# A change to a kernel

A Trainium2 kernel in raw Bass. Each change is traced through the code before it is run; then its result is given, and at the end why.

## The inputs

The reference program's inputs, by name, type and shape:

~~~text
L0_attn_a_x: float32 [16, 256, 128]
L0_attn_a_w_in: float32 [384, 128]
L0_attn_a_b_in: float32 [384]
L0_attn_a_w_out: float32 [128, 128]
L0_attn_a_b_out: float32 [128]
L0_attn_b_W_x: float32 [128, 96]
L0_attn_b_W_dt: float32 [64, 128]
L0_attn_b_b_dt: float32 [128]
L0_attn_b_A_log: float32 [128, 16]
L0_attn_b_D: float32 [128]
L0_attn_b_W_out: float32 [128, 128]
L0_attn_b_b_out: float32 [128]
L0_ffn_gate_w: float32 [128, 8]
L0_ffn_w1: float32 [8, 128, 512]
L0_ffn_w2: float32 [8, 512, 128]
~~~

## The kernel

This version passes the check below. Parts that the changes do not touch are left out, as marked.

~~~python
from contextlib import ExitStack
import concourse.bass as bass
from concourse import mybir
P = 128
F32 = mybir.dt.float32
BF16 = mybir.dt.bfloat16
F32R = mybir.dt.float32r
U32 = mybir.dt.uint32
ALU = mybir.AluOpType
ACT = mybir.ActivationFunctionType
AX = mybir.AxisListType
LN_EPS = 1e-5
SCAN_EPS = 1e-12
class Progress:
    def __init__(self, sem, events):
        self.sem, self.events, self.told = sem, events, 0
    def at(self, event, b):
        return self.sem, b * len(self.events) + (self.events.index(event) + 1)
    def done(self, event):
        assert self.events[self.told % len(self.events)] == event, (event, self.events[self.told % len(self.events)])
        self.told += 1
        return self.sem, 1
def moe_hybrid_kernel(nc, x, wqkT, wvT, b_qk, b_v, woT, b_o, W_x, W_dt, b_dt, A_logT, D_skip, W_out, b_out2,
                      gate_w, w1, w2, out):
    NSEQ, L, D = x.shape
    T = L // P
    H = 16
    DH = D // H
    E, _, FF = w1.shape
    FC = FF // P
    R = W_dt.shape[0]
    N = A_logT.shape[0] // D
    SCALE = float(DH) ** -0.5
    assert D == P and T == 2 and FC == 4 and E == 8 and N == 16
    HALVES = 2 * E
    NSC = 3
    ROUNDS = H
    HG = 4
    LOW_COPY = (2, 1)
    CHUNKS = T * N * D // 512
# ... lines 41 to 43 left out
    with ctx:
        def sb(name, shape, dt=F32):
            return ctx.enter_context(nc.sbuf_tensor(name, shape, dt))
        def bank(name):
            return ctx.enter_context(nc.psum_tensor(name, [P, 512], F32))
        def sem(name):
            return ctx.enter_context(nc.semaphore(name))
        ident = sb("ident", [P, P])
# ... lines 52 to 57 stand in the diff
        ln_eps = sb("ln_eps", [P, 1])
        scan_eps = sb("scan_eps", [P, 1])
# ... lines 60 to 65 left out
        bo_s = sb("bo_s", [P, P])
# ... lines 67 to 69 left out
        Abc = sb("Abc", [P, N * D])
        D_s = sb("D_s", [P, P])
        wout_s = sb("wout_s", [P, P])
        bout_s = sb("bout_s", [P, P])
        gate_s = sb("gate_s", [P, E])
        w1_h = sb("w1_h", [P, E * FF], F32R)
        w1_l = sb("w1_l", [P, E * FF], F32R)
        w2_h = sb("w2_h", [P, E * FC * P], F32R)
        w2_l = sb("w2_l", [P, E * FC * P], F32R)
        xin = sb("xin", [P, T, P])
        x1 = sb("x1", [P, T, P])
        x2 = sb("x2", [P, T, P])
        x3 = sb("x3", [P, T, P])
# ... lines 83 to 89 left out
        qk = sb("qk", [P, HG, 2, L], F32R)
        v_s = sb("v_s", [P, T, P])
        nmx = sb("nmx", [P, T, H])
        Z = sb("Z", [P, T, H])
# ... lines 94 to 100 stand in the diff
        s_rs = sb("s_rs", [P, T])
        u_s = sb("u_s", [P, T, P])
# ... lines 103 to 119 stand in the diff
        p_rs = sb("p_rs", [P, T])
        p_xn = sb("p_xn", [P, T, P])
        p_xnT = sb("p_xnT", [P, L])
# ... lines 123 to 134 left out
        xsT_h = sb("xsT_h", [P, E, L], F32R)
        xsT_l = sb("xsT_l", [P, E, L], F32R)
# ... lines 137 to 150 stand in the diff
        rounds = range(ROUNDS)
# ... lines 152 to 168 left out
        attn_dve = Progress(sem("attn_dve"), ["st0", "stats0", "stats1", "xn0", "xn"] + in_halves("qk", "v", "max")
                            + ["rz", "attsum", "o", "x1"])
        attn_act = Progress(sem("attn_act"), ["ln", "rstd", "xnT"] + in_halves("qk", None, "exp", 1) + ["oT"])
# ... lines 172 to 183 stand in the diff
                                                           "diff", "sum", "rec", "w", "hot", "hotw", "comb"]
                                    + [f"xs{r}" for r in range(E // 2)])
            prep_act[ly] = Progress(sem(f"prep{ly}_act"), ["ln", "rstd", "xnT", "texp"] + [f"xs{r}" for r in range(E // 2)])
            prep_pe[ly] = Progress(sem(f"prep{ly}_pe"), ["xnT", "lg"] + [f"xs{r}" for r in range(E // 2)])
# ... lines 188 to 194 left out
        def has(b):
            return not isinstance(b, int) or 0 <= b < NSEQ
        def wait_latest(eng, *uses):
            for progress, event, b in uses:
                if has(b):
                    eng.wait_ge(*progress.at(event, b))
# ... lines 201 to 207 stand in the diff
                phase2(i)
# ... lines 209 to 214 left out
        last_round = [max(r for r in rounds if r % NSC == n) for n in range(NSC)]
        last_chunk = [max(k for k in chunks if k % NSC == n) for n in range(NSC)]
        def round_bank(r):
# ... lines 218 to 223 stand in the diff
        @block.sync
# ... lines 225 to 231 stand in the diff
                sp.dma_start(out_v[b], xo[:]).then_inc(s_out, 16)
            load_x(0)
            for dst, src in ((wqk_s, wqkT), (wv_s, wvT), (bqk_s, b_qk), (wo_s, woT)):
                sp.dma_start(dst[:], src).then_inc(w_attn, 16)
# ... lines 236 to 244 stand in the diff
            def phase2(i):
                if not isinstance(i, int) or i + 1 < NSEQ:
# ... lines 247 to 258 left out
        W_SCAN = 16 * 7
        @block.gpsimd
        def _(pool):
# ... lines 262 to 274 left out
            pool.affine_select(out=ident[:], in_=ident[:], compare_op=ALU.not_equal, fill=1.0, base=0,
                               pattern=[[-1, P]], channel_multiplier=1).then_inc(c_pool, 1)
            pool.affine_select(out=upto[:], in_=upto[:], compare_op=ALU.is_ge, fill=0.0, base=0,
                               pattern=[[1, P]], channel_multiplier=-1).then_inc(c_pool, 1)
            pool.affine_select(out=after[:], in_=after[:], compare_op=ALU.is_gt, fill=0.0, base=0,
# ... lines 280 to 306 stand in the diff
                    if ly == 2:
                        wait_latest(pool, (prep_pe[1], f"xs{E // 2 - 1}", b + 1), (prep_pe[2], f"xs{E // 2 - 1}", b - 1))
                    else:
                        wait_latest(pool, (prep_pe[2], f"xs{E // 2 - 1}", b - 2), (prep_pe[1], f"xs{E // 2 - 1}", b - 1))
                pool.tensor_tensor(xs[:, c], p_xn[:, c].unsqueeze(1).broadcast_to([P, E, P]),
                                   comb[:, c].unsqueeze(2).broadcast_to([P, E, P]),
                                   ALU.mult).then_inc(*prep_pool[ly].done(f"xs{c}"))
            def phase1(i):
# ... lines 315 to 347 stand in the diff
                act.wait_ge(*progress.at("ln", b))
                act.activation(rs[:], lv[:], ACT.Exp, scale=-0.5).then_inc(*progress.done("rstd"))
# ... lines 350 to 352 left out
            def attn_qk(b, g):
# ... lines 354 to 356 left out
                for n in range(2):
                    last = act.activation(qk[:, g, n, :], qk_bank(g)[:, n * L:(n + 1) * L], ACT.Identity, bias=bqk_m[:, g, n:n + 1],
                                          scale=copy_rows[:, LOW_COPY[n]:LOW_COPY[n] + 1])
                last.then_inc(*attn_act.done(f"qk{g}"))
            def attn_exp(b, r):
                act.wait_ge(*attn_dve.at(f"max{r}", b))
                for c in range(T):
                    last = act.activation(probs[:, r % NSC, c], sc[r % NSC][:, c * L:(c + 1) * L], ACT.Exp, bias=nmx[:, c, r:r + 1],
                                          accum_out=Z[:, c, r:r + 1])
                last.then_inc(*attn_act.done(f"exp{r}"))
            def attn_oT(b):
                act.wait_ge(*attn_pe.at("oT", b))
                act.activation(a_xnT[:], ma[:, 0:L], ACT.Copy).then_inc(*attn_act.done("oT"))
# ... lines 370 to 377 left out
            def scan_softplus(b):
# ... lines 379 to 381 left out
                act.activation(dneg[:], dneg[:], ACT.Ln, bias=ones[:, 0:1]).then_inc(*scan_act.done("log"))
            def scan_R(b):
                act.wait_ge(*scan_pe.at("R", b))
# ... lines 385 to 409 stand in the diff
            def prep_xnT(ly, b):
                act.wait_ge(*prep_pe[ly].at("xnT", b))
                act.activation(p_xnT[:], mp[:, 0:L], ACT.Copy).then_inc(*prep_act[ly].done("xnT"))
# ... lines 413 to 415 left out
            def prep_xsT(ly, b, r):
                act.wait_ge(*prep_pe[ly].at(f"xs{r}", b))
                wait_latest(act, *((exp_pe[l], f"h{2 * r + 1}1", n) for l, n in previous_pass(ly, b)))
                act.activation(xsT_h[:, 2 * r:2 * r + 2, :], round_bank(r)[:].rearrange("p (e t) -> p e t", e=2),
                               ACT.Copy).then_inc(*prep_act[ly].done(f"xs{r}"))
# ... lines 421 to 427 left out
            def phase1(i):
                for half in range(HALVES + 1):
# ... lines 430 to 443 left out
                    if half == 7 and has(i - 2):
                        rstd(prep_act[2], prep_dve[2], i - 2, p_mv, p_lv, p_rs)
                    if half == 8 and has(i - 2):
# ... lines 447 to 466 stand in the diff
                    if half == 3 and has(i - 1):
# ... lines 468 to 488 stand in the diff
            run(act, phase1, phase2)
        @block.vector
        def _(dve):
# ... lines 492 to 495 left out
            dve.tensor_scalar(wqk_s[:, :, 0, :], wqk_s[:, :, 0, :], SCALE, None, ALU.mult).then_inc(c_dve, 1)
            dve.tensor_scalar(bqk_s[:, :, 0], bqk_s[:, :, 0], SCALE, None, ALU.mult).then_inc(c_dve, 1)
            dve.wait_ge(c_dve, 3)
# ... lines 499 to 512 stand in the diff
                dve.wait_ge(*progress.at("st0", b))
                dve.memset(tick[:], 0.0)
                dve.bn_aggr(mv[:, 0, :], st[:, 0, :]).then_inc(*progress.done("stats0"))
# ... lines 516 to 541 left out
            def attn_out(b):
# ... lines 543 to 547 left out
                dve.tensor_tensor(v_s[:].rearrange("p c (h d) -> p (c h) d", d=DH), v_s[:].rearrange("p c (h d) -> p (c h) d", d=DH),
                                  attsum[:].rearrange("p c h -> p (c h)").unsqueeze(2).broadcast_to([P, T * H, DH]),
                                  ALU.mult).then_inc(*attn_dve.done("o"))
            def attn_add(b):
# ... lines 552 to 558 stand in the diff
                stats(scan_dve, b, x2, s_st, s_mv)
            def scan_norm(b):
# ... lines 561 to 609 stand in the diff
                dve.wait_ge(*(attn_dve.at("x1", b) if ly == 1 else scan_dve.at("x3", b)))
# ... lines 611 to 659 left out
            def prep_low(ly, b, r):
                dve.wait_ge(*prep_act[ly].at(f"xs{r}", b))
                e = slice(2 * r, 2 * r + 2)
                dve.tensor_tensor(xsT_l[:, e, :], round_bank(r)[:].rearrange("p (e t) -> p e t", e=2),
                                  xsT_h[:, e, :].bitcast(F32), ALU.subtract).then_inc(*prep_dve[ly].done(f"xs{r}"))
# ... lines 665 to 670 left out
            def phase1(i):
                for half in range(HALVES + 1):
                    if half % 2 == 1 and has(i - 1):
                        hidden(1, i - 1, half // 2, 1)
                    if half == 0 and isinstance(i, int) and i == 0:
                        attn_stats(0)
# ... lines 677 to 693 stand in the diff
                    if half == 7 and has(i - 2):
# ... lines 695 to 699 left out
                    if has(i):
                        for r in attn_rounds(half):
# ... lines 702 to 709 stand in the diff
                for half in range(HALVES + 1):
                    if half % 2 == 1 and has(i - 2):
                        hidden(2, i - 2, half // 2, 1)
                    if half == 1:
                        if has(i - 1):
                            fin_add(1, i - 1)
# ... lines 716 to 729 stand in the diff
                    if half == 7 and has(i):
# ... lines 731 to 746 stand in the diff
        @block.tensor
# ... lines 748 to 753 stand in the diff
                for c in range(T):
                    last = pe.transpose(dst[:, c * P:(c + 1) * P], src[:, c, :], ident[:])
                last.then_inc(*progress.done(event))
            def token_products(dst, srcT, w, progress, event):
                for c in range(T):
                    last = pe.matmul(dst[:, c * P:(c + 1) * P], srcT[:, c * P:(c + 1) * P], w[:], start=True, stop=True)
# ... lines 760 to 812 left out
            def scan_R(b):
                pe.wait_ge(*scan_dve.at("delta", b))
                pe.matmul(ma[:, 0:P], after[:], delta[:, 0, :], start=True, stop=False)
                pe.matmul(ma[:, 0:P], ones[:], delta[:, 1, :], start=False, stop=True)
# ... lines 817 to 834 stand in the diff
                token_products(mp, uT, wout_s, scan_pe, "out")
# ... lines 836 to 843 left out
            def prep_xsT(ly, b, r):
                if r == 0:
                    pe.wait_ge(*prep_dve[ly].at("lg", b))
                    pe.wait_ge(*prep_pool[ly].at("xs1", b))
                elif r == 1 and ly == 2:
                    wait_latest(pe, (attn_dve, "v", b + 2), (scan_act, "R", b))
                elif r == 1:
                    wait_latest(pe, (scan_act, "R", b - 1), (attn_act, "oT", b))
                else:
                    pe.wait_ge(*prep_dve[ly].at(f"xs{r - 2}", b))
                for e in range(2):
                    for c in range(T):
                        o = (e * T + c) * P
                        last = pe.transpose(round_bank(r)[:, o:o + P], xs[:, c, 2 * r + e, :], ident[:])
                last.then_inc(*prep_pe[ly].done(f"xs{r}"))
            def fin_t(ly, b):
# ... lines 860 to 865 left out
                for c in range(T):
# ... lines 867 to 872 stand in the diff
                    if e:
# ... lines 874 to 876 left out
                    for k in range(2):
                        f = slice(e * FF + (2 * w + k) * P, e * FF + (2 * w + k + 1) * P)
                        for wt, xt in ((w1_h, xsT_h), (w1_l, xsT_h), (w1_h, xsT_l)):
                            last = pe.matmul(hb[w][:, k * L:(k + 1) * L], wt[:, f], xt[:, e, :], start=(wt is w1_h and xt is xsT_h),
# ... lines 881 to 886 stand in the diff
                    for k in range(FC):
# ... lines 888 to 890 left out
                        last = pe.matmul(acc[:, 0:L], wt[:, f], ht[:, e % 2, k, :], start=(e == 0 and k == 0 and ready is exp_act and wt is w2_h),
# ... lines 892 to 894 left out
            def experts(ly, b, half):
                if half % 2 == 0:
                    expert_up(ly, b, half // 2)
# ... lines 898 to 908 stand in the diff
                        attn_xnT(i)
# ... lines 910 to 917 left out
                    if half == 8 and has(i - 2):
# ... lines 919 to 926 stand in the diff
                    if has(i - 1):
                        experts(1, i - 1, half)
                if has(i - 1):
                    expert_down(1, i - 1, E - 1)
                if has(i - 2):
                    prep_xsT(2, i - 2, E // 2 - 1)
            def phase2(i):
# ... lines 934 to 942 stand in the diff
                    if half == 4 and has(i - 1):
# ... lines 944 to 961 stand in the diff
                    prep_xsT(1, i, E // 2 - 1)
# ... lines 963 to 965 left out
def kernel(**inputs):
# ... lines 967 to 971 left out
    D = a["L0_attn_a_x"].shape[-1]
    H = 16
# ... lines 974 to 1004 left out
~~~

## The check

Each version is built for the chip and then run in the instruction-level simulator with its race detector on. The run must end, and the outputs must be finite and agree with the reference within bounds. A version can fail by a data race, a semaphore race, a deadlock, NaN or inf, wrong values, a read of memory that it has not written, or a refusal by the build. The simulator fills memory that was never written with NaN and refuses most reads of bytes that still belong to an earlier tile.

## Change 1, to the kernel above

~~~diff
--- before.py
+++ after.py
@@ -52,6 +52,8 @@
         upto = sb("upto", [P, P])
         after = sb("after", [P, P])
         ones = sb("ones", [P, P])
+        upto_r = sb("upto_r", [P, P], F32R)
+        ones_r = sb("ones_r", [P, P], F32R)
         iota8 = sb("iota8", [P, E])
         tick = sb("tick", [P, 1])
         copy_rows = sb("copy_rows", [P, 4])
@@ -94,7 +96,6 @@
         rz = sb("rz", [P, T, H])
         attsum = sb("attsum", [P, T, H])
         probs = sb("probs", [P, NSC, T, L], BF16)
-        xb1 = sb("xb1", [P, T, P])
         s_st = sb("s_st", [P, T, 6])
         s_mv = sb("s_mv", [P, T, 2])
         s_lv = sb("s_lv", [P, T])
@@ -103,17 +104,17 @@
         uT = sb("uT", [P, L])
         dlrT = sb("dlrT", [R, L])
         bc = sb("bc", [P, T, 2 * N])
-        dpre = sb("dpre", [P, T, P])
         dneg = sb("dneg", [P, T, P])
         delta = sb("delta", [P, T, P])
         du = sb("du", [P, T, P])
         Rs = sb("Rs", [P, T, P])
-        Ea = sb("Ea", [P, T, N * D])
-        rr = sb("rr", [P, T, N * D])
-        Pb = sb("Pb", [P, T, N * D])
+        SLOTS = 4
+        rings = sb("rings", [P, 2 * SLOTS, 4 * D])
+        P_h = sb("P_h", [P, T, N * D], F32R)
+        P_l = sb("P_l", [P, T, N * D], F32R)
+        ysum = sb("ysum", [P, 4 * D])
         y_s = sb("y_s", [P, T, P])
         uD = sb("uD", [P, T, P])
-        xb2 = sb("xb2", [P, T, P])
         p_st = sb("p_st", [P, T, 6])
         p_mv = sb("p_mv", [P, T, 2])
         p_lv = sb("p_lv", [P, T])
@@ -137,14 +138,14 @@
         hid_h = sb("hid_h", [P, 2, FC, L], F32R)
         hid_l = sb("hid_l", [P, 2, FC, L], F32R)
         accT = sb("accT", [P, L])
-        w1_s = rr[:].rearrange("p c n -> p (c n)")
-        w2_s = Pb[:].rearrange("p c n -> p (c n)")
         hb = [bank("h_bank0"), bank("h_bank1")]
         acc = bank("acc_bank")
         sc = [bank(f"sc_bank{n}") for n in range(NSC)]
         ma = bank("mix_bank")
         mp = bank("prep_bank")
-        w_attn, w_scan, w_gate, w_w1, w_w2 = (sem(f"w_{n}") for n in ("attn", "scan", "gate", "w1", "w2"))
+        w_attn, w_scan, w_gate = (sem(f"w_{n}") for n in ("attn", "scan", "gate"))
+        w_loaded = [sem(f"w_loaded{e}") for e in range(E)]
+        w_high, w_low = sem("w_high"), sem("w_low")
         c_pool, c_dve, c_act = sem("const_pool"), sem("const_dve"), sem("const_act")
         s_xin = sem("xin_loaded")
         s_out = sem("out_stored")
@@ -172,12 +173,20 @@
         attn_pe = Progress(sem("attn_pe"), ["xnT"] + in_halves("qk", "v", "score") + ["oT", "out"])
         attn_pool = Progress(sem("attn_pool"), ["xb"])
         chunks = range(CHUNKS)
-        scan_dve = Progress(sem("scan_dve"), ["st0", "stats0", "stats1", "u0", "u", "dpre", "dneg", "delta", "du", "P0", "P1", "P2", "X0", "P3",
-                                              "X1", "P4", "X2", "P5", "X3", "P6", "X4", "y0", "P7", "X5", "X6", "X7", "y", "yD", "x3"])
-        scan_act = Progress(sem("scan_act"), ["ln", "rstd", "uT", "dlr", "bc", "exp", "log", "R", "E0"]
-                            + [f"{w}{k - (w != 'E')}" for k in range(1, CHUNKS) for w in "ELr"] + [f"L{CHUNKS - 1}", f"r{CHUNKS - 1}", "yT"])
+        AHEAD = 3
+        scan_dve = Progress(sem("scan_dve"), ["st0", "stats0", "stats1", "u0", "u", "dpre", "dneg", "delta", "du", "P0", "P1", "P2",
+                                              "P3", "X0", "P4", "X1", "P5", "X2", "P6", "X3", "P7", "X4", "X5", "X6", "X7",
+                                              "x3"])
+        scan_act = Progress(sem("scan_act"), ["ln", "rstd", "uT", "dlr", "bc", "exp", "log", "R", "E0", "L0", "r0"]
+                            + [e for k in range(1, CHUNKS) for e in (f"E{k}", f"L{k}", f"h{k - 1}", f"r{k}")] + [f"h{CHUNKS - 1}", "yT"])
         scan_pe = Progress(sem("scan_pe"), ["uT", "xdbl", "dpre", "R"] + [f"S{k}" for k in chunks] + ["yT", "out"])
-        scan_pool = Progress(sem("scan_pool"), [f"arg{k}" for k in chunks] + ["uD", "xb"])
+        pool_order = ([("arg", k) for k in range(AHEAD)] + [("arg", 3), ("low", 0), ("arg", 4), ("low", 1), ("arg", 5), ("low", 2), ("arg", 6),
+                       ("low", 3), ("arg", 7), ("low", 4), ("add", 1), ("low", 5), ("add", 2)],
+                      [("add", 3), ("low", 6), ("low", 7), ("add", 5), ("add", 6), ("add", 7)])
+        tile_end = ("half", "y")
+        scan_pool = Progress(sem("scan_pool"), ["uD", "xb"] + [e for w, k in pool_order[0] + pool_order[1] for e in
+                                                               [f"{w}{k}"] + ([f"{n}{k // 4}" for n in tile_end] if w == "add" and k % 4 == 3 else [])]
+                             + ["yD"])
         prep_dve, prep_act, prep_pe, prep_pool, exp_pe, exp_act, exp_dve, fin_pe, fin_act, fin_dve = ({} for _ in range(10))
         for ly in (1, 2):
             prep_dve[ly] = Progress(sem(f"prep{ly}_dve"), ["st0", "stats0", "stats1", "xn0", "xn", "lg", "top0", "top1", "topi",
@@ -201,7 +210,7 @@
                     return
         def previous_pass(ly, b):
             return ((2, b - 2), (1, b - 1)) if ly == 1 else ((1, b + 1), (2, b - 1))
-        PREP_ROUNDS = {13: 0, 14: 1, 15: 2, 16: 3}
+        PREP_ROUNDS = {1: {10: 0, 11: 1, 12: 2, 16: 3}, 2: {13: 0, 14: 1, 15: 2, 16: 3}}
         def run(eng, phase1, phase2):
             def step(i):
                 phase1(i)
@@ -218,6 +227,10 @@
             return (mp, ma)[r % 2]
         def qk_bank(g):
             return (ma, mp)[g % 2]
+        def exp_slot(k):
+            return rings[:, k % SLOTS]
+        def rec_slot(k):
+            return rings[:, SLOTS + k % SLOTS]
         def quarter(k):
             return k // 4, slice((k % 4) * 512, (k % 4 + 1) * 512), range((k % 4) * 4, (k % 4) * 4 + 4)
         block = ctx.enter_context(nc.Block())
@@ -225,7 +238,7 @@
         def _(sp):
             def load_x(b):
                 if not isinstance(b, int) or b > 0:
-                    sp.wait_ge(*attn_pool.at("xb", b - 1))
+                    sp.wait_ge(*attn_dve.at("x1", b - 1))
                 sp.dma_start(xin[:], x_v[b]).then_inc(s_xin, 16)
             def store(b):
                 sp.wait_ge(*fin_dve[2].at("x", b))
@@ -236,9 +249,12 @@
             for dst, src in ((bv_s, b_v), (bo_s, b_o)):
                 sp.dma_start(dst[:], src.partition_broadcast(P)).then_inc(w_attn, 16)
             sp.dma_start(gate_s[:], gate_w).then_inc(w_gate, 16)
-            sp.dma_start(w1_s.rearrange("p (e f) -> p e f", e=E), w1.rearrange("e d f -> d e f")).then_inc(w_w1, 16)
-            sp.dma_start(w2_s.rearrange("p (e k d) -> p e k d", e=E, k=FC),
-                         w2.rearrange("e (k f) d -> f e k d", f=P)).then_inc(w_w2, 16)
+            for e in range(E):
+                sp.dma_start(rings[:, e], w1[e]).then_inc(w_loaded[e], 16)
+            for e in range(E):
+                sp.wait_ge(w_low, e + 1)
+                sp.dma_start(rings[:, e].rearrange("p (k d) -> p k d", k=FC),
+                             w2[e].rearrange("(k f) d -> f k d", f=P)).then_inc(w_loaded[e], 16)
             def phase1(i):
                 if has(i - 3):
                     store(i - 3)
@@ -280,27 +296,62 @@
                                pattern=[[-1, P]], channel_multiplier=1).then_inc(c_pool, 1)
             pool.wait_ge(w_attn, W_ATTN)
             pool.wait_ge(w_scan, W_SCAN)
+            def split(w, e):
+                n, dst, high = ((0, w1_l, w1_h), (1, w2_l, w2_h))[w - 1]
+                pool.wait_ge(w_high, n * E + e + 1)
+                f = slice(e * FF, (e + 1) * FF)
+                pool.tensor_tensor(dst[:, f], rings[:, e], high[:, f].bitcast(F32), ALU.subtract).then_inc(w_low, 1)
             def attn_residual(b):
                 pool.wait_ge(s_xin, 16 * (b + 1))
-                wait_latest(pool, (attn_dve, "x1", b - 1))
                 pool.wait_ge(*attn_dve.at("xn", b))
-                pool.tensor_tensor(xb1[:], xin[:], bo_s[:].unsqueeze(1).broadcast_to([P, T, P]),
+                pool.tensor_tensor(xin[:], xin[:], bo_s[:].unsqueeze(1).broadcast_to([P, T, P]),
                                    ALU.add).then_inc(*attn_pool.done("xb"))
             def scan_exponents(b, k):
                 c, s, _ = quarter(k)
                 if k == 0:
                     pool.wait_ge(*scan_act.at("R", b))
-                    pool.wait_ge(c_dve, 6)
-                    wait_latest(pool, (scan_dve, "y", b - 1))
-                pool.tensor_tensor(Ea[:, c, s].rearrange("p (n d) -> p n d", d=D), Rs[:, c].unsqueeze(1).broadcast_to([P, 4, D]),
+                if k < SLOTS:
+                    wait_latest(pool, (scan_pool, f"low{k + SLOTS}", b - 1))
+                else:
+                    pool.wait_ge(*scan_pool.at(f"low{k - SLOTS}", b))
+                pool.tensor_tensor(exp_slot(k).rearrange("p (n d) -> p n d", d=D), Rs[:, c].unsqueeze(1).broadcast_to([P, 4, D]),
                                    Abc[:, s].rearrange("p (n d) -> p n d", d=D), ALU.mult).then_inc(*scan_pool.done(f"arg{k}"))
+            def scan_low(b, k):
+                c, s, _ = quarter(k)
+                pool.wait_ge(*scan_act.at(f"h{k}", b))
+                pool.tensor_tensor(P_l[:, c, s], exp_slot(k), P_h[:, c, s].bitcast(F32), ALU.subtract).then_inc(*scan_pool.done(f"low{k}"))
+            def scan_sum(b, k):
+                c = k // 4
+                pool.wait_ge(*scan_dve.at(f"X{k}", b))
+                if k % 4 == 1:
+                    if c:
+                        pool.wait_ge(*scan_pool.at("y0", b))
+                    else:
+                        wait_latest(pool, (scan_pool, "y1", b - 1))
+                    pool.tensor_tensor(ysum[:], rec_slot(k - 1), rec_slot(k), ALU.add).then_inc(*scan_pool.done(f"add{k}"))
+                    return
+                pool.wait_ge(*scan_pool.at(f"add{k - 1}", b))
+                pool.tensor_tensor(ysum[:], ysum[:], rec_slot(k), ALU.add).then_inc(*scan_pool.done(f"add{k}"))
+                if k % 4 == 3:
+                    pool.wait_ge(*scan_pool.at(f"add{k}", b))
+                    pool.tensor_tensor(ysum[:, 0:2 * D], ysum[:, 0:2 * D], ysum[:, 2 * D:4 * D],
+                                       ALU.add).then_inc(*scan_pool.done(f"half{c}"))
+                    pool.wait_ge(*scan_pool.at(f"half{c}", b))
+                    wait_latest(pool, (scan_pe, "yT", b - 1))
+                    pool.tensor_tensor(y_s[:, c], ysum[:, 0:D], ysum[:, D:2 * D], ALU.add).then_inc(*scan_pool.done(f"y{c}"))
+            def scan_order(b, part):
+                for what, k in pool_order[part]:
+                    {"arg": scan_exponents, "low": scan_low, "add": scan_sum}[what](b, k)
             def scan_rest(b):
                 pool.wait_ge(*scan_dve.at("u", b))
-                wait_latest(pool, (scan_dve, "x3", b - 1))
+                wait_latest(pool, (scan_pool, "yD", b - 1))
                 pool.tensor_tensor(uD[:], u_s[:], D_s[:].unsqueeze(1).broadcast_to([P, T, P]),
                                    ALU.mult).then_inc(*scan_pool.done("uD"))
-                pool.tensor_tensor(xb2[:], x2[:], bout_s[:].unsqueeze(1).broadcast_to([P, T, P]),
+                pool.tensor_tensor(x2[:], x2[:], bout_s[:].unsqueeze(1).broadcast_to([P, T, P]),
                                    ALU.add).then_inc(*scan_pool.done("xb"))
+            def scan_skip(b):
+                pool.wait_ge(*scan_pool.at("y1", b))
+                pool.tensor_tensor(y_s[:], y_s[:], uD[:], ALU.add).then_inc(*scan_pool.done("yD"))
             def prep_scale(ly, b, c):
                 pool.wait_ge(*prep_dve[ly].at("comb", b))
                 if c == 0:
@@ -315,33 +366,38 @@
                 if has(i):
                     attn_residual(i)
                 if has(i - 2):
+                    scan_order(i - 2, 1)
+                    scan_skip(i - 2)
                     prep_scale(2, i - 2, 0)
                     prep_scale(2, i - 2, 1)
+                if isinstance(i, int) and i == 0:
+                    for e in range(E):
+                        split(1, e)
+                    pool.wait_ge(c_act, 1)
+                    pool.tensor_scalar(Abc[:], Abc[:], -1.0, None, ALU.mult).then_inc(c_pool, 1)
+                    pool.wait_ge(c_pool, 6 + E + 4)
             def phase2(i):
                 if has(i - 1):
-                    for k in range(3):
-                        scan_exponents(i - 1, k)
+                    scan_rest(i - 1)
                 if has(i):
                     prep_scale(1, i, 0)
+                    prep_scale(1, i, 1)
+                if isinstance(i, int) and i == 0:
+                    for e in range(E):
+                        split(2, e)
                 if has(i - 1):
-                    scan_exponents(i - 1, 3)
-                if has(i):
-                    prep_scale(1, i, 1)
-                if has(i - 1):
-                    for k in range(4, CHUNKS):
-                        scan_exponents(i - 1, k)
-                    scan_rest(i - 1)
+                    scan_order(i - 1, 0)
             run(pool, phase1, phase2)
         @block.scalar
         def _(act):
             act.preload_act_table_set("natural_log_exp_and_others")
             act.wait_ge(c_pool, 6 + E + 3)
-            act.wait_ge(w_scan, W_SCAN)
-            act.activation(Abc[:], Abc[:], ACT.Exp).then_inc(c_act, 1)
-            act.wait_ge(w_w1, 16)
-            act.activation(w1_h[:], w1_s, ACT.Copy).then_inc(c_act, 1)
-            act.wait_ge(w_w2, 16)
-            act.activation(w2_h[:], w2_s, ACT.Copy).then_inc(c_act, 1)
+            act.activation(upto_r[:], upto[:], ACT.Copy)
+            act.activation(ones_r[:], ones[:], ACT.Copy)
+            def split(w, e):
+                n, dst = ((0, w1_h), (1, w2_h))[w - 1]
+                act.wait_ge(w_loaded[e], 16 * (n + 1))
+                act.activation(dst[:, e * FF:(e + 1) * FF], rings[:, e], ACT.Copy).then_inc(w_high, 1)
             def rstd(progress, dve, b, mv, lv, rs):
                 act.wait_ge(*dve.at("stats1", b))
                 act.activation(lv[:], mv[:, :, 1], ACT.Ln, bias=ln_eps[:]).then_inc(*progress.done("ln"))
@@ -385,25 +441,32 @@
                 act.activation(Rs[:], ma[:, 0:T * P].rearrange("p (c d) -> p c d", c=T),
                                ACT.Copy).then_inc(*scan_act.done("R"))
             def scan_E(b, k):
+                act.wait_ge(*scan_pool.at(f"arg{k}", b))
+                act.activation(exp_slot(k), exp_slot(k), ACT.Exp).then_inc(*scan_act.done(f"E{k}"))
+            def scan_L(b, k):
+                act.wait_ge(*scan_act.at(f"E{k}", b))
+                if k >= SLOTS:
+                    act.wait_ge(*scan_pool.at(f"add{max(k - SLOTS, 1)}", b))
+                else:
+                    wait_latest(act, (scan_pool, f"add{max(k, 1) + SLOTS}", b - 1))
+                act.activation(rec_slot(k), exp_slot(k), ACT.Ln, bias=scan_eps[:]).then_inc(*scan_act.done(f"L{k}"))
+            def scan_r(b, k):
+                act.wait_ge(*scan_act.at(f"L{k}", b))
+                act.activation(rec_slot(k), rec_slot(k), ACT.Exp, scale=-1.0).then_inc(*scan_act.done(f"r{k}"))
+            def scan_high(b, k):
                 c, s, _ = quarter(k)
-                act.wait_ge(*scan_pool.at(f"arg{k}", b))
-                act.activation(Ea[:, c, s], Ea[:, c, s], ACT.Exp).then_inc(*scan_act.done(f"E{k}"))
-            def scan_L(b, k):
-                c, s, _ = quarter(k)
-                act.wait_ge(*scan_act.at(f"E{k}", b))
+                act.wait_ge(*scan_dve.at(f"P{k}", b))
                 if k == 0:
-                    wait_latest(act, (scan_dve, f"X{CHUNKS - 1}", b - 1))
-                act.activation(rr[:, c, s], Ea[:, c, s], ACT.Ln, bias=scan_eps[:]).then_inc(*scan_act.done(f"L{k}"))
-            def scan_r(b, k):
-                c, s, _ = quarter(k)
-                act.wait_ge(*scan_act.at(f"L{k}", b))
-                act.activation(rr[:, c, s], rr[:, c, s], ACT.Exp, scale=-1.0).then_inc(*scan_act.done(f"r{k}"))
+                    wait_latest(act, (scan_pe, f"S{CHUNKS - 1}", b - 1))
+                act.activation(P_h[:, c, s], exp_slot(k), ACT.Copy).then_inc(*scan_act.done(f"h{k}"))
             def scan_exps(b, k):
                 if k < CHUNKS:
                     scan_E(b, k)
+                    scan_L(b, k)
                 if k > 0:
-                    scan_L(b, k - 1)
-                    scan_r(b, k - 1)
+                    scan_high(b, k - 1)
+                if k < CHUNKS:
+                    scan_r(b, k)
             def scan_yT(b):
                 act.wait_ge(*scan_pe.at("yT", b))
                 act.activation(uT[:], mp[:, 0:L], ACT.Copy).then_inc(*scan_act.done("yT"))
@@ -447,20 +510,28 @@
                         prep_xnT(2, i - 2)
                     if half == 10 and has(i - 2):
                         prep_texp(2, i - 2)
-                    if half in PREP_ROUNDS and has(i - 2):
-                        prep_xsT(2, i - 2, PREP_ROUNDS[half])
+                    if half in PREP_ROUNDS[2] and has(i - 2):
+                        prep_xsT(2, i - 2, PREP_ROUNDS[2][half])
                     if has(i):
                         for r in attn_rounds(half - 1):
                             attn_exp(i, r)
+                    if isinstance(i, int) and i == 0 and half < E:
+                        split(1, half)
                     if half % 2 == 0 and half < HALVES and has(i - 1):
                         hidden(1, i - 1, half // 2, 0)
             def phase2(i):
                 for half in range(HALVES + 1):
+                    if isinstance(i, int) and i == 0:
+                        if half == 0:
+                            act.wait_ge(w_scan, W_SCAN)
+                            act.activation(Abc[:], Abc[:], ACT.Exp).then_inc(c_act, 1)
+                        if half >= HALVES - E and half < HALVES:
+                            split(2, half - (HALVES - E))
                     if half % 2 == 1 and has(i - 2):
                         hidden(2, i - 2, half // 2, 1)
                     if half == 0 and has(i - 1):
                         fin_acc(1, i - 1)
-                    if half == 0 and has(i):
+                    if half == 1 and has(i):
                         attn_oT(i)
                     if half == 2 and has(i - 1):
                         rstd(scan_act, scan_dve, i - 1, s_mv, s_lv, s_rs)
@@ -468,21 +539,21 @@
                         scan_uT(i - 1)
                     if half == 4 and has(i - 1):
                         scan_xdbl(i - 1)
-                    if half == 3 and has(i):
+                    if half == 4 and has(i):
                         rstd(prep_act[1], prep_dve[1], i, p_mv, p_lv, p_rs)
-                    if half == 4 and has(i):
+                    if half == 5 and has(i):
                         prep_xnT(1, i)
                     if half == 6 and has(i - 1):
                         scan_softplus(i - 1)
-                    if half == 6 and has(i):
+                    if half == 7 and has(i):
                         prep_texp(1, i)
-                    if half == 8 and has(i - 1):
+                    if half == 9 and has(i - 1):
                         scan_R(i - 1)
-                    if half in PREP_ROUNDS and has(i):
-                        prep_xsT(1, i, PREP_ROUNDS[half])
+                    if half in PREP_ROUNDS[1] and has(i):
+                        prep_xsT(1, i, PREP_ROUNDS[1][half])
                     if 9 <= half < HALVES and has(i - 1):
                         scan_exps(i - 1, half - 9)
-                    if half == 15 and has(i + 1):
+                    if half == 8 and has(i + 1):
                         rstd(attn_act, attn_dve, i + 1, a_mv, a_lv, a_rs)
                     if half % 2 == 0 and half < HALVES and has(i - 2):
                         hidden(2, i - 2, half // 2, 0)
@@ -499,14 +570,7 @@
             for n in range(2):
                 r = LOW_COPY[n]
                 dve.tensor_scalar(bqk_m[:, :, n], bqk_s[:, :, n], copy_rows[:, r:r + 1], None, ALU.mult).then_inc(c_dve, 1)
-            dve.wait_ge(c_act, 1)
-            dve.tensor_scalar(Abc[:], Abc[:], -1.0, None, ALU.mult).then_inc(c_dve, 1)
-            dve.wait_ge(c_dve, 6)
             dve.wait_ge(w_scan, W_SCAN)
-            dve.wait_ge(c_act, 2)
-            dve.tensor_tensor(w1_l[:], w1_s, w1_h[:].bitcast(F32), ALU.subtract).then_inc(c_dve, 1)
-            dve.wait_ge(c_act, 3)
-            dve.tensor_tensor(w2_l[:], w2_s, w2_h[:].bitcast(F32), ALU.subtract).then_inc(c_dve, 1)
             def stats(progress, b, src, st, mv):
                 dve.bn_stats(st[:, 0, :], src[:, 0, :])
                 dve.bn_stats(st[:, 1, :], src[:, 1, :]).then_inc(*progress.done("st0"))
@@ -552,7 +616,7 @@
                 dve.wait_ge(*attn_pe.at("out", b))
                 wait_latest(dve, (fin_dve[1], "x", b - 1))
                 dve.wait_ge(*attn_pool.at("xb", b))
-                dve.tensor_tensor(x1[:], mp[:, 0:T * P].rearrange("p (c d) -> p c d", c=T), xb1[:],
+                dve.tensor_tensor(x1[:], mp[:, 0:T * P].rearrange("p (c d) -> p c d", c=T), xin[:],
                                   ALU.add).then_inc(*attn_dve.done("x1"))
             def scan_stats(b):
                 dve.wait_ge(*fin_dve[1].at("x", b))
@@ -561,49 +625,40 @@
                 normalise(scan_dve, scan_act, b, x2, s_mv, s_rs, u_s, ("u0", "u"))
             def scan_dpre(b):
                 dve.wait_ge(*scan_pe.at("dpre", b))
-                dve.tensor_tensor(dpre[:], ma[:, 0:T * P].rearrange("p (c d) -> p c d", c=T),
+                dve.tensor_tensor(delta[:], ma[:, 0:T * P].rearrange("p (c d) -> p c d", c=T),
                                   bdt_s[:].unsqueeze(1).broadcast_to([P, T, P]), ALU.add).then_inc(*scan_dve.done("dpre"))
                 dve.wait_ge(*scan_dve.at("dpre", b))
-                dve.scalar_tensor_tensor(out=dneg[:], in0=dpre[:], scalar=-1.0, in1=dpre[:], op0=ALU.mult,
+                dve.scalar_tensor_tensor(out=dneg[:], in0=delta[:], scalar=-1.0, in1=delta[:], op0=ALU.mult,
                                          op1=ALU.min).then_inc(*scan_dve.done("dneg"))
             def scan_delta(b):
                 dve.wait_ge(*scan_act.at("log", b))
-                dve.scalar_tensor_tensor(out=delta[:], in0=dpre[:], scalar=0.0, in1=dneg[:], op0=ALU.max,
+                dve.scalar_tensor_tensor(out=delta[:], in0=delta[:], scalar=0.0, in1=dneg[:], op0=ALU.max,
                                          op1=ALU.add).then_inc(*scan_dve.done("delta"))
                 dve.wait_ge(*scan_dve.at("delta", b))
                 dve.tensor_tensor(du[:], delta[:], u_s[:], ALU.mult).then_inc(*scan_dve.done("du"))
             def scan_inputs(b, k):
                 c, _, states = quarter(k)
-                dve.wait_ge(*scan_act.at(f"E{k}", b))
+                dve.wait_ge(*scan_act.at(f"L{k}", b))
                 if k == 0:
                     dve.wait_ge(*scan_dve.at("du", b))
                 for n in states:
-                    s = slice(n * D, (n + 1) * D)
-                    last = dve.scalar_tensor_tensor(out=Pb[:, c, s], in0=Ea[:, c, s], scalar=bc[:, c, n:n + 1],
-                                                    in1=du[:, c, :], op0=ALU.mult, op1=ALU.mult)
+                    e = exp_slot(k)[:, (n % 4) * D:(n % 4 + 1) * D]
+                    last = dve.scalar_tensor_tensor(out=e, in0=e, scalar=bc[:, c, n:n + 1], in1=du[:, c, :], op0=ALU.mult, op1=ALU.mult)
                 last.then_inc(*scan_dve.done(f"P{k}"))
             def scan_weigh(b, k):
                 c, _, states = quarter(k)
                 dve.wait_ge(*scan_pe.at(f"S{k}", b))
                 dve.wait_ge(*scan_act.at(f"r{k}", b))
                 for n in states:
-                    s = slice(n * D, (n + 1) * D)
-                    last = dve.scalar_tensor_tensor(out=Ea[:, c, s], in0=sc[k % NSC][:, (n % 4) * D:(n % 4 + 1) * D],
-                                                    scalar=bc[:, c, N + n:N + n + 1], in1=rr[:, c, s], op0=ALU.mult, op1=ALU.mult)
+                    s = slice((n % 4) * D, (n % 4 + 1) * D)
+                    last = dve.scalar_tensor_tensor(out=rec_slot(k)[:, s], in0=sc[k % NSC][:, s], scalar=bc[:, c, N + n:N + n + 1],
+                                                    in1=rec_slot(k)[:, s], op0=ALU.mult, op1=ALU.mult)
                 last.then_inc(*scan_dve.done(f"X{k}"))
-            def scan_y(b, c):
-                dve.wait_ge(*scan_dve.at(f"X{4 * c + 3}", b))
-                dve.tensor_reduce(y_s[:, c, :], Ea[:, c].rearrange("p (n d) -> p d n", n=N), AX.X,
-                                  ALU.add).then_inc(*scan_dve.done("y" if c else "y0"))
-            def scan_skip(b):
-                dve.wait_ge(*scan_pool.at("uD", b))
-                dve.wait_ge(*scan_dve.at("y", b))
-                dve.tensor_tensor(y_s[:], y_s[:], uD[:], ALU.add).then_inc(*scan_dve.done("yD"))
             def scan_add(b):
                 dve.wait_ge(*scan_pe.at("out", b))
                 wait_latest(dve, (fin_dve[2], "x", b - 1))
                 dve.wait_ge(*scan_pool.at("xb", b))
-                dve.tensor_tensor(x3[:], mp[:, 0:T * P].rearrange("p (c d) -> p c d", c=T), xb2[:],
+                dve.tensor_tensor(x3[:], mp[:, 0:T * P].rearrange("p (c d) -> p c d", c=T), x2[:],
                                   ALU.add).then_inc(*scan_dve.done("x3"))
             def prep_stats(ly, b):
                 src = x1 if ly == 1 else x3
@@ -677,17 +732,14 @@
                         attn_norm(0)
                     if half == 0 and has(i - 2):
                         scan_inputs(i - 2, 7)
-                    if half < 3 and has(i - 2):
-                        scan_weigh(i - 2, 5 + half)
+                    if half < 4 and has(i - 2):
+                        scan_weigh(i - 2, 4 + half)
                     if half == 1 and has(i - 3):
                         fin_add(2, i - 3)
                     if half in GROUP_HALVES and has(i):
                         attn_qk(i, half - 1)
                     if half == V_HALF and has(i):
                         attn_v(i)
-                    if half == 3 and has(i - 2):
-                        scan_y(i - 2, 1)
-                        scan_skip(i - 2)
                     if half == 6 and has(i - 2):
                         scan_add(i - 2)
                         prep_stats(2, i - 2)
@@ -702,8 +754,8 @@
                             attn_max(i, r)
                     if half % 2 == 0 and half < HALVES and has(i - 1):
                         hidden(1, i - 1, half // 2, 0)
-                    if half in PREP_ROUNDS and has(i - 2):
-                        prep_low(2, i - 2, PREP_ROUNDS[half])
+                    if half in PREP_ROUNDS[2] and has(i - 2):
+                        prep_low(2, i - 2, PREP_ROUNDS[2][half])
                     if half == HALVES and has(i):
                         attn_out(i)
             def phase2(i):
@@ -716,14 +768,14 @@
                             scan_stats(i - 1)
                     if half == 2 and has(i - 1):
                         scan_norm(i - 1)
-                    if half == 2 and has(i):
+                    if half == 3 and has(i):
                         attn_add(i)
                         prep_stats(1, i)
-                    if half == 3 and has(i):
+                    if half == 4 and has(i):
                         prep_norm(1, i)
                     if half == 5 and has(i - 1):
                         scan_dpre(i - 1)
-                    if half == 5 and has(i):
+                    if half == 6 and has(i):
                         prep_top(1, i)
                     if half == 7 and has(i - 1):
                         scan_delta(i - 1)
@@ -731,16 +783,14 @@
                         prep_weights(1, i)
                     if 9 <= half < HALVES and has(i - 1):
                         scan_inputs(i - 1, half - 9)
-                    if half in PREP_ROUNDS and has(i):
-                        prep_low(1, i, PREP_ROUNDS[half])
-                    if half == 14 and has(i + 1):
+                    if half in PREP_ROUNDS[1] and has(i):
+                        prep_low(1, i, PREP_ROUNDS[1][half])
+                    if half == 7 and has(i + 1):
                         attn_stats(i + 1)
-                    if half == HALVES and has(i + 1):
+                    if half == 8 and has(i + 1):
                         attn_norm(i + 1)
-                    if 11 <= half < HALVES and has(i - 1):
-                        scan_weigh(i - 1, half - 11)
-                    if half == 15 and has(i - 1):
-                        scan_y(i - 1, 0)
+                    if 12 <= half < HALVES and has(i - 1):
+                        scan_weigh(i - 1, half - 12)
                     if half % 2 == 0 and half < HALVES and has(i - 2):
                         hidden(2, i - 2, half // 2, 0)
             run(dve, phase1, phase2)
@@ -748,6 +798,7 @@
         def _(pe):
             pe.wait_ge(c_pool, 6 + E + 3)
             pe.wait_ge(w_attn, W_ATTN)
+            pe.wait_ge(c_dve, 5)
             pe.wait_ge(w_scan, W_SCAN)
             pe.wait_ge(w_gate, 16)
             def transposes(dst, src, progress, event):
@@ -817,18 +868,21 @@
                 pe.matmul(ma[:, P:2 * P], after[:], delta[:, 1, :], start=True, stop=True).then_inc(*scan_pe.done("R"))
             def scan_sums(b, k):
                 c, s, _ = quarter(k)
-                pe.wait_ge(*scan_dve.at(f"P{k}", b))
+                pe.wait_ge(*scan_pool.at(f"low{k}", b))
                 if k >= NSC:
                     pe.wait_ge(*scan_dve.at(f"X{k - NSC}", b))
                 else:
                     wait_latest(pe, (attn_act, f"exp{last_round[k]}", b + 1), (scan_dve, f"X{last_chunk[k]}", b - 1))
+                products = [(upto_r, P_h[:, c, s]), (upto_r, P_l[:, c, s])]
                 if c == 1:
-                    pe.matmul(sc[k % NSC][:], ones[:], Pb[:, 0, s], start=True, stop=False)
-                pe.matmul(sc[k % NSC][:], upto[:], Pb[:, c, s], start=(c == 0), stop=True).then_inc(*scan_pe.done(f"S{k}"))
+                    products += [(ones_r, P_h[:, 0, s]), (ones_r, P_l[:, 0, s])]
+                for n, (w, v) in enumerate(products):
+                    last = pe.matmul(sc[k % NSC][:], w[:], v, start=(n == 0), stop=(n == len(products) - 1))
+                last.then_inc(*scan_pe.done(f"S{k}"))
             def scan_yT(b):
                 wait_latest(pe, (attn_dve, f"qk{HG - 1}", b + 2), (fin_dve[2], "x", b - 1),
                             (prep_dve[1], f"xs{E // 2 - 2}", b + 1))
-                pe.wait_ge(*scan_dve.at("yD", b))
+                pe.wait_ge(*scan_pool.at("yD", b))
                 transposes(mp, y_s, scan_pe, "yT")
             def scan_proj(b):
                 pe.wait_ge(*scan_act.at("yT", b))
@@ -867,6 +921,8 @@
                     last = pe.transpose(mp[:, c * P:(c + 1) * P], accT[:, c * P:(c + 1) * P], ident[:])
                 last.then_inc(*fin_pe[ly].done("t"))
             def expert_up(ly, b, e):
+                if ly == 1 and isinstance(b, int) and b == 0:
+                    pe.wait_ge(w_low, e + 1)
                 if e % 2 == 0:
                     pe.wait_ge(*prep_dve[ly].at(f"xs{e // 2}", b))
                 for w in range(2):
@@ -881,6 +937,8 @@
                                              stop=(xt is xsT_l))
                     last.then_inc(*exp_pe[ly].done(f"h{e}{w}"))
             def expert_down(ly, b, e):
+                if ly == 1 and isinstance(b, int) and b == 0:
+                    pe.wait_ge(w_low, E + e + 1)
                 if e == 0:
                     wait_latest(pe, *((fin_act[l], "acc", n) for l, n in previous_pass(ly, b)))
                 for ready, wt, ht in ((exp_act, w2_h, hid_h), (exp_act, w2_l, hid_h), (exp_dve, w2_h, hid_l)):
@@ -898,11 +956,9 @@
                 elif half > 1:
                     expert_down(ly, b, half // 2 - 1)
             def phase1(i):
-                if isinstance(i, int) and i == 1:
-                    pe.wait_ge(c_dve, 8)
                 for half in range(HALVES):
-                    if half < 2 and has(i - 2):
-                        scan_sums(i - 2, 6 + half)
+                    if half < 3 and has(i - 2):
+                        scan_sums(i - 2, 5 + half)
                     if half == 1 and has(i - 3):
                         fin_t(2, i - 3)
                     if half == 0 and has(i):
@@ -919,8 +975,8 @@
                         prep_xnT(2, i - 2)
                     if half == 9 and has(i - 2):
                         prep_logits(2, i - 2)
-                    if half in PREP_ROUNDS and has(i - 2):
-                        prep_xsT(2, i - 2, PREP_ROUNDS[half])
+                    if half in PREP_ROUNDS[2] and has(i - 2):
+                        prep_xsT(2, i - 2, PREP_ROUNDS[2][half])
                     if has(i):
                         for r in attn_rounds(half):
                             attn_score(i, r)
@@ -934,9 +990,9 @@
                 for half in range(HALVES):
                     if half == 1 and has(i - 1):
                         fin_t(1, i - 1)
-                    if half == 0 and has(i):
+                    if half == 1 and has(i):
                         attn_oT(i)
-                    if half == 2 and has(i):
+                    if half == 3 and has(i):
                         attn_proj(i)
                     if half == 3 and has(i - 1):
                         scan_uT(i - 1)
@@ -944,18 +1000,18 @@
                         scan_xdbl(i - 1)
                     if half == 5 and has(i - 1):
                         scan_dpre(i - 1)
-                    if half == 4 and has(i):
+                    if half == 5 and has(i):
                         prep_xnT(1, i)
-                    if half == 5 and has(i):
+                    if half == 6 and has(i):
                         prep_logits(1, i)
+                    if half in PREP_ROUNDS[1] and has(i):
+                        prep_xsT(1, i, PREP_ROUNDS[1][half])
+                    if half >= 11 and has(i - 1):
+                        scan_sums(i - 1, half - 11)
+                    if has(i - 2):
+                        experts(2, i - 2, half)
                     if half == 8 and has(i - 1):
                         scan_R(i - 1)
-                    if half in PREP_ROUNDS and has(i):
-                        prep_xsT(1, i, PREP_ROUNDS[half])
-                    if half >= 10 and has(i - 1):
-                        scan_sums(i - 1, half - 10)
-                    if has(i - 2):
-                        experts(2, i - 2, half)
                 if has(i - 2):
                     expert_down(2, i - 2, E - 1)
                 if has(i):
~~~

### Trace

1. Hunks in order.
- Buffers: adds upto_r, ones_r, rings (8 slots of 512 fp32), P_h, P_l, ysum. Drops xb1, xb2, dpre, Ea, rr, Pb, w1_s, w2_s.
- Semaphores: w_w1 and w_w2 become w_loaded[e], w_high, w_low.
- Event lists of scan_dve, scan_act and scan_pool are rewritten. pool_order is new, and PREP_ROUNDS is split into a table per layer.
- SP: per-expert weight loads; load_x waits for x1.
- Pool: split, in-place xin and x2, scan_low, scan_sum, scan_skip, a new order.
- ACT: casts of upto and ones, split, scan_L, scan_high, scan_exps reordered, halves shifted.
- DVE: scan_inputs in place in exp_slot, scan_weigh in place in rec_slot, scan_y and scan_skip removed, delta in place, halves shifted.
- PE: float32r products in scan_sums, w_low waits, halves shifted.

2. Space per partition. Removed: Ea, rr, Pb at 16384 bytes each, plus three tiles of 1024, giving 52224. Added: rings 8*512*4 = 16384, P_h and P_l 32768, ysum 2048, two 512-byte tiles, giving 52224. Net growth is zero.

3. Startup weights. SP loads w1[e] into rings[e]. ACT split(1,e) waits 16 and increments w_high. Pool split waits w_high e+1 and increments w_low. SP then waits w_low e+1 before it loads w2[e], so both readers of slot e are finished. ACT split(2,e) waits 32 on that expert's own semaphore. Pool split(2,e) waits w_high 8+e+1, and PE waits w_low 8+e+1. ACT issues split 1 in phase1(0) halves 0 to 7 and split 2 in phase2(0) halves 8 to 15. Pool reaches split 2 after prep_scale(1,0), whose comb comes from DVE half 8. No circle here.

4. Abc. ACT exponentiates it in phase2(0) half 0. Pool, at the end of phase1(0), does `pool.wait_ge(c_act, 1)`, negates, then waits c_pool 6+E+4, one above the 6+E+3 of the constants. Pool's first use is in scan_exponents of phase2(1). Ordered.

5. In-place xin: can x_v[b+1] overwrite it early? attn_residual waits "xn" before adding, x1 waits "xb", and load_x waits `attn_dve.at("x1", b - 1)`. Closed. In-place x2: `pool.wait_ge(*scan_dve.at("u", b))` covers the normalise reads, and x3 waits "xb". The next x2 write is fin_add, whose waits are left out, but it stands later on DVE's queue than x3 and than prep_stats, which waits for x3.

6. scan_dve order against its list. Phase2 halves 9, 10, 11 give P0, P1, P2; half 12 gives P3, X0; half 13 P4, X1; half 14 P5, X2; half 15 P6, X3. Phase1 half 0 gives P7, X4, then X5, X6, X7 at halves 1 to 3. This matches the list, so no assertion fires.

7. scan_act order. scan_exps(0) issues E0, L0, r0. scan_exps(k) issues Ek, Lk, h(k-1), rk. scan_exps(8) issues h7. The list reads the same, so the build passes this too.

8. scan_pool order. Part 0 is arg0, arg1, arg2, arg3, low0, arg4, low1, arg5, low2, arg6, low3, arg7, low4, add1, low5, add2. Part 1 is add3 (half0, y0), low6, low7, add5, add6, add7 (half1, y1), then yD. Every name waited on exists.

9. rec_slot reuse. L4 takes slot 4+0, which held r0/X0; its reader is add1. The wait is `act.wait_ge(*scan_pool.at(f"add{max(k - SLOTS, 1)}", b))`, which gives add1 for k=4 and k=5, add2 for k=6, add3 for k=7. As a data guard this covers every slot. The question left is whether add1 can occur before L4.

10. Run b=0 in phase2(1). Half 9, ACT: E0 (arg0), L0 (no wait, b-1 is absent), r0. DVE: P0 after L0. Half 10, ACT: E1, L1, h0 (needs P0), r1. Pool: arg0 to arg3, then low0 after h0, arg4. Half 11, ACT: E2, L2, h1, r2; Pool low1, arg5. PE half 11: S0 after low0. Half 12, ACT: E3, L3, h2, r3; Pool low2, arg6. DVE half 12: P3, then X0 after S0 and r0. All of this proceeds.

11. Half 13, ACT calls scan_exps(b, 4): `scan_E(b, k)` for E4 needs arg4, which is done. Then `scan_L(b, k)` for L4 waits for add1 of the same b. Only after it comes `scan_high(b, k - 1)`, which gives h3.

Pool, having issued arg6, is at low3, whose first line is `pool.wait_ge(*scan_act.at(f"h{k}", b))`, so h3. add1 stands after low3, arg7 and low4 in pool_order[0]. Pool's sequencer cannot pass the wait, so add1 is never issued.

The circle: L4 waits for add1; add1 stands behind low3; low3 waits for h3; h3 stands behind L4 on ACT.

12. Can the counter be met by another route? scan_pool.at("add1", 0) is the index of add1 plus one, and all increments come from Pool in list order. With uD and xb in front, low3 is event 13, arg7 14, low4 15 and add1 16. Pool has posted 12 when it stops. ACT waits for 16 and holds at it. Similarly scan_act never reaches h3. Even with h3 earlier, low4 would wait for h4, which stands in scan_exps(5), also behind L4. The block is independent of timing and data and occurs for the first sequence.

13. Remaining places, briefly. rec_slot for k<4 waits add5, add5, add6, add7 of b-1, the right readers. S_k waits low{k}, and P_h is guarded by `scan_pe, S7, b-1`; P_l is written after h{k}, which carries that order. exp_slot(k) for k>=4 waits low{k-4}, the last reader. The upto_r and ones_r casts have no increment, but later ACT increments precede h0, which PE sees through low0; ScalarE's queue is strict FIFO. P_h and P_l are F32R like the expert operands, and the sc bank is written with one start=True at n=0. GpSimd operands are all in SBUF; the Trainium skill's PSUM page bars it from PSUM, and nothing here reads PSUM from Pool.

14. Weighing. Data guards, event lists and space all close. The cycle between ACT's L4 and Pool's low3 is certain on every schedule, and no certain fault precedes it. The forecast is a hang when ACT reaches the fifth chunk of the first sequence's scan.

Verdict before the run: it deadlocks (chance of passing: 3 in 100).

### Result

The version deadlocked.

~~~text
DeadlockException: Deadlock detected!
simulate(): machine quiescent with 18 timeline(s) still parked — deadlock:
  core 0 I-1090: parked on SemWait { wait: SyncWait { sync_type: semaphore, id: 125, ant_name: Some("scan_pool"), wait_mode: sem_ge_imm, wait_value: Some(16), wait_reg: None }, receive_overhead_ns: 8 }
  core 0 I-234: parked on SemWait { wait: SyncWait { sync_type: semaphore, id: 123, ant_name: Some("scan_act"), wait_mode: sem_ge_imm, wait_value: Some(26), wait_reg: None }, receive_overhead_ns: 35 }
  core 0 I-3037: parked on SemWait { wait: SyncWait { sync_type: semaphore, id: 123, ant_name: Some("scan_act"), wait_mode: sem_ge_imm, wait_value: Some(25), wait_reg: None }, receive_overhead_ns: 7 }
[cut]
~~~

## Trying a fix

Step 11 found it: `scan_pool` 16 is L4's wait for add1, `scan_act` 26 is low3's for h3. `scan_act` 25 is P4's for L4, with X1 behind P4, so moving add1 alone fails. Add1 must precede low3, add2 low5, X1 P4. The message is cut.

~~~diff
--- before.py
+++ after.py
@@ -176,5 +176,5 @@
         AHEAD = 3
         scan_dve = Progress(sem("scan_dve"), ["st0", "stats0", "stats1", "u0", "u", "dpre", "dneg", "delta", "du", "P0", "P1", "P2",
-                                              "P3", "X0", "P4", "X1", "P5", "X2", "P6", "X3", "P7", "X4", "X5", "X6", "X7",
+                                              "X0", "P3", "X1", "P4", "X2", "P5", "X3", "P6", "P7", "X4", "X5", "X6", "X7",
                                               "x3"])
         scan_act = Progress(sem("scan_act"), ["ln", "rstd", "uT", "dlr", "bc", "exp", "log", "R", "E0", "L0", "r0"]
@@ -182,5 +182,5 @@
         scan_pe = Progress(sem("scan_pe"), ["uT", "xdbl", "dpre", "R"] + [f"S{k}" for k in chunks] + ["yT", "out"])
         pool_order = ([("arg", k) for k in range(AHEAD)] + [("arg", 3), ("low", 0), ("arg", 4), ("low", 1), ("arg", 5), ("low", 2), ("arg", 6),
-                       ("low", 3), ("arg", 7), ("low", 4), ("add", 1), ("low", 5), ("add", 2)],
+                       ("add", 1), ("low", 3), ("arg", 7), ("low", 4), ("add", 2), ("low", 5)],
                       [("add", 3), ("low", 6), ("low", 7), ("add", 5), ("add", 6), ("add", 7)])
         tile_end = ("half", "y")
@@ -782,4 +782,6 @@
                     if half == 7 and has(i):
                         prep_weights(1, i)
+                    if 12 <= half < HALVES and has(i - 1):
+                        scan_weigh(i - 1, half - 12)
                     if 9 <= half < HALVES and has(i - 1):
                         scan_inputs(i - 1, half - 9)
@@ -790,6 +792,4 @@
                     if half == 8 and has(i + 1):
                         attn_norm(i + 1)
-                    if 12 <= half < HALVES and has(i - 1):
-                        scan_weigh(i - 1, half - 12)
                     if half % 2 == 0 and half < HALVES and has(i - 2):
                         hidden(2, i - 2, half // 2, 0)
~~~

X1 needs only S1 and r1, so add1 now comes before L4; likewise X2 and add2 before L6, and X3 and add3 before L7. DVE issues X0, P3 through X3, P6, then P7, X4, which matches the new list, and space is unchanged. The risk is a race that the hang hid, in the in-place x2 or the new Pool sums, or a wait in the left-out lines. A pass is more likely than not. Chance of passing: 70 in 100.

The patched version passed the check.

The pass confirms that the patched order frees L4 and lets the run end; it was not run on a chip. It cures the fault. DVE gives up issuing P3 to P6 ahead of X0 to X3. Required were X1 ahead of P4, add1 ahead of low3 and add2 ahead of low5; no run tested them singly, and the other swaps only keep the rotation regular. "X1 needs only S1 and r1" names its waits; P3 also stands ahead of it.

## Why change 1 failed

The code decides this: an engine passes its waits in the order in which they are issued, so the work that releases a ring slot must not stand behind work that needs the next use of that slot.

Before the change nothing like this could arise at L4. `Ea` and `rr` held all chunks, and `scan_L` waited on a consumer at k=0 alone, for the last X of the sequence before.

A chip would hang too: these are the kernel's own semaphore waits, and the Trainium skill's hang page lists an unsatisfiable set of waits as a cause.

The trace in hindsight. The forecast was right, and step 11 decided it with a true cycle. Step 12's event numbers recount exactly, and step 2's 52224 bytes on each side also holds.

Two details do not hold. Step 10 says "L0 (no wait, b-1 is absent)", but `scan_L` always waits for E of the same chunk, event 9 for k=0; only the ring wait is absent.

Steps 11 and 12 missed a further circle through DVE: add1 waits for X1, which stands behind P4 in DVE's half 13, and P4 waits for L4. Reordering Pool alone would therefore not have freed L4. They also left unnamed the same slip two chunks on: L6 waits for add2, add2 stands behind low5, and low5 waits for h5, which ACT issues after L6.

The other is step 3's DVE half 8 for comb, taken from lines left out of the change: the fix's diff prints `prep_weights(1, i)` under `if half == 7 and has(i):`. That this call makes comb is read from its name, since its body is left out; the deadlock does not rest on it. Step 5's place for fin_add is printed, but its waits are left out, as that step says. The failing run did not reach the guards of later chunks and sequences; the patched version's run did, and the check found no fault in them.

To carry over. When a change turns a full buffer into a ring, list for each slot-reuse wait what stands ahead of the releasing instruction on its engine, and ahead of each instruction that this one waits for on other engines, and check that none of it needs work queued behind that wait. Repeat this for every later chunk, since freeing one may only move the circle.
